# Two-layer transformer forward pass: causal attention and routed expert feed-forward

A Trainium2 kernel in raw Bass, and a series of changes to it. Each change is traced through the code, then its result is given.

Each of two layers normalises `xs`, projects queries, keys and values, runs causal attention in 8 steps of four heads, and adds an expert feed-forward over 16 units and 4 chunks of 512 tokens. TensorE transposes and multiplies into eight PSUM banks; ScalarE evacuates, splits and takes Exp; VectorE does statistics, maxima and residual adds; GPSIMD finishes splits and reciprocal deviations; the sync queue issues every DMA. Queries and keys are split into three bf16 parts, pass through six `hml` slots to DRAM, and come back stacked so that one matmul forms all partial products. Scores are computed query-major for the row maxima and again key-major, with the negated maximum as extra rows, for Exp. All order between engines comes from counting semaphores, each raised by the producing instruction or DMA.

## The inputs

The reference program's inputs, by name, type and shape:

~~~text
L0_attn_a_x: float32 [2, 1024, 256]
L0_attn_a_w_qkv: float32 [256, 288]
L0_attn_a_b_qkv: float32 [288]
L0_attn_a_w_fc: float32 [256, 256]
L0_attn_a_b_fc: float32 [256]
L0_attn_b_Wq: float32 [256, 256]
L0_attn_b_Wk: float32 [256, 256]
L0_attn_b_Wv: float32 [256, 256]
L0_attn_b_Wo: float32 [256, 256]
L0_ffn_w12: float32 [8, 256, 256]
L0_ffn_w3: float32 [8, 256, 128]
L0_ffn_router_w: float32 [8, 256]
L0_ffn_expert_bias: float32 [8]
L0_ffn_sw1: float32 [1024, 256]
L0_ffn_sw2: float32 [1024, 256]
L0_ffn_sw3: float32 [256, 1024]
~~~

## The kernel

This version passes the check below. Parts that the changes do not touch are left out, as marked.

~~~python
from contextlib import ExitStack
import numpy as np
import concourse.bass as bass
from concourse import mybir
F32 = mybir.dt.float32
F32R = mybir.dt.float32r
BF16 = mybir.dt.bfloat16
U16 = mybir.dt.uint16
U32 = mybir.dt.uint32
ACT = mybir.ActivationFunctionType
ALU = mybir.AluOpType
AX = mybir.AxisListType
NB, N, E = 2, 1024, 256
H, D = 16, 16
P = 128
T = NB * N
TT = T // P
CH = 512
NCH = T // CH
TC = CH // P
KE = E // P
G = H // 4
STEPS = NB * G
QT = N // P
HALF = QT // 2
NEXP = 8
UNITS = 16
FS = UNITS * NCH
EPS = 1e-5
NEG = -1e30
ROWS = 96
ALIBI = 6
PRODUCTS = [(0, 0), (1, 0), (2, 0), (0, 1), (1, 1), (0, 2)]
RUNS = [(0, 3), (3, 5), (5, 6)]
SBANKS = 3
KM_BANKS = (0, 1, 2)
SU_BANKS = (3, 6, 7)
# ... lines 38 to 46 left out
SU = score_units()
NSU = len(SU) + 1
QUADS = [(kt, part) for kt in range(QT) for part in range(kt // HALF, 2)]
PIECES = 4 * len(QUADS)
LAST_QUAD = (QUADS.index((HALF - 1, 0)), QUADS.index((QT - 1, 1)))
def queries(q):
    kt, part = QUADS[q]
    return max(CH * part, P * kt), CH * (part + 1)
# ... lines 55 to 74 left out
FC_BEHIND = {20 + 7 * t: t for t in range(4)}
PV_LAG = 2
PV_BEHIND = 1
INVERT_AT, DIVIDE_AT = (2, 20), (19, 33)
QKV = [[("kv", 0), ("q", 0), ("q", 1)],
       [("q", 0), ("q", 1), ("k", 0), ("k", 1), ("v", 0), ("v", 1)]]
SPLIT = [3, 4]
PBUFS = 6
def qkv_index(l, c, m):
    return (l and NCH * len(QKV[0])) + len(QKV[l]) * c + m
def split_index(l, c, m):
    return (l and NCH * SPLIT[0]) + SPLIT[l] * c + m
def turns(l, s):
    return (l and len(range(s % SBANKS, STEPS, SBANKS))), s // SBANKS + 1
def wait(eng, sem, count):
    if not isinstance(count, int) or count > 0:
        eng.wait_ge(sem, count)
def split_product(pe, out, terms):
    for n, (lh, ll, rh, rl) in enumerate(terms):
# ... lines 94 to 97 left out
def program(nc, x, w_a, b_a, fc_a, w_b, fc_b, w_units, router, ebias, iota, consts, slopes, krows, out):
# ... lines 99 to 103 left out
    q_parts = [nc.dram_tensor(f"q_parts{l}", (NB, 3, D, H, N), BF16).ap() for l in range(2)]
    inverses = nc.dram_tensor("inverses", (2 * STEPS, 2, 4, CH), F32).ap()
    k_parts = [nc.dram_tensor(f"k_parts{l}", (NB, 3, D, (1, H)[l], N), BF16).ap() for l in range(2)]
    with ExitStack() as ctx:
        def sb(name, shape, dt):
            return ctx.enter_context(nc.sbuf_tensor(name, shape, dt))
        def sem(name):
            return ctx.enter_context(nc.semaphore(name))
        xs = sb("xs", [P, TT, E], F32)
        st = sb("st", [P, TT, 6], F32)
        mv = sb("mv", [P, TT, 2], F32)
        ve = sb("ve", [P, TT], F32)
        rstd = sb("rstd", [P, TT], F32)
        zero = sb("zero", [P, 1], F32)
        mhalf = sb("mhalf", [P, TC], F32)
        cst = sb("cst", [P, 3, P], F32)
        ident = cst[:, 0, :]
        cstb = sb("cstb", [P, 3, P], BF16)
        identb, mask_q, mask_k = cstb[:, 0, :], cstb[:, 1, :], cstb[:, 2, :]
        bias_a = sb("bias_a", [P, 3], F32)
        wraw = sb("wraw", [P, KE, 768], F32)
        wp_h, wp_l = (sb(f"wp_{n}", [P, KE, 768], F32R) for n in "hl")
        wfc = sb("wfc", [P, G, E], F32)
        rt_h, rt_l = (sb(f"rt_{n}", [P, KE, P], F32R) for n in "hl")
        vp = sb("vp", [P, TT, H, 32], F32)
# ... lines 129 to 143 left out
        ctx.enter_context(nc.sbuf_tensor("arena", [P, base[-1] - nc.sbuf_base], mybir.dt.uint8))
# ... lines 145 to 167 left out
        st_ps = [ctx.enter_context(nc.psum_tensor(f"st_ps{n}", [P, N], F32)) for n in range(2)]
        o_ps = ctx.enter_context(nc.psum_tensor("o_ps", [P, N], F32))
        su_ps = [ctx.enter_context(nc.psum_tensor(f"su_ps{n}", [P, CH], F32)) for n in range(2)]
        bank = [st_ps[0][:, 0:CH], st_ps[0][:, CH:N], st_ps[1][:, 0:CH], st_ps[1][:, CH:N],
                o_ps[:, 0:CH], o_ps[:, CH:N], su_ps[0][:, :], su_ps[1][:, :]]
        x_in = [sem(f"x_in{c}") for c in range(NCH)]
        const_in, wraw_in, wfc_in, unit_in = sem("const_in"), sem("wraw_in"), sem("wfc_in"), [sem("unit_in0"), sem("unit_in1")]
        const_ready, w_split, unit_split, ones_set = sem("const_ready"), sem("w_split"), sem("unit_split"), sem("ones_set")
        ln_stats, ln_aggr, ln_var, ln_rstd, xn_done = (sem(n) for n in ("ln_stats", "ln_aggr", "ln_var", "ln_rstd", "xn_done"))
        tr_done, xth_done, xtl_done = sem("tr_done"), sem("xth_done"), sem("xtl_done")
        qkv_done, evac_done, vt_done, vc_done = sem("qkv_done"), sem("evac_done"), sem("vt_done"), sem("vc_done")
        high_done, rest_done, mid_done, parts_done = (sem(n) for n in ("high_done", "rest_done", "mid_done", "parts_done"))
        parts_out = [sem(f"parts_out{n}") for n in range(PBUFS)]
        stk_in = [sem(f"stk_in{n}") for n in range(SBANKS)]
        max_in = [sem(f"max_in{n}") for n in range(SBANKS)]
        keys_in = [sem("keys_in0"), sem("keys_in1")]
        su_ready, su_used, mc_done, nm_step, nm_done = (sem(n) for n in ("su_ready", "su_used", "mc_done", "nm_step", "nm_done"))
        st_ready, p_ready, pv_done, ou_done, inv_done, ot_done = (
            sem(n) for n in ("st_ready", "p_ready", "pv_done", "ou_done", "inv_done", "ot_done"))
        sums_in, inv_out, inv_in = sem("sums_in"), sem("inv_out"), sem("inv_in")
        fc_done, fc_added = sem("fc_done"), sem("fc_added")
        rt_done, sig_done, rtt_done, rt_used, rt_step, comb_done = (
            sem(n) for n in ("rt_done", "sig_done", "rtt_done", "rt_used", "rt_step", "comb_done"))
        g_ready, u_ready, silu_done, h_done, hh_done, hl_done, down_done, added = (
            sem(n) for n in ("g_ready", "u_ready", "silu_done", "h_done", "hh_done", "hl_done", "down_done", "added"))
        out_sent = sem("out_sent")
        def step_no(l, s):
            return STEPS * l + s
        def stk_count(l, s):
            before, own = turns(l, s)
            return 16 * (len(RUNS) * before + (len(RUNS), 2 * len(RUNS) + 1)[l] * own)
        def max_count(l, s):
            before, own = turns(l, s)
            return 16 * 3 * (before + own)
        def batch_parts_out(l, b, n):
            return 16 * len(range(n, split_index(l, NCH // NB * (b + 1), 0), PBUFS))
        block = ctx.enter_context(nc.Block())
        @block.sync
        def _(sp):
            for c in range(NCH):
                sp.dma_start(xs[:, TC * c:TC * c + TC, :], x_v[:, TC * c:TC * c + TC, :]).then_inc(x_in[c], 16)
                if c == 0:
                    sp.dma_start(cst[:, :, :], consts).then_inc(const_in, 16)
                    sp.dma_start(wraw[:, :, 0:3 * P], w_a_v).then_inc(wraw_in, 16)
            sp.dma_start(bias_a[:, :], b_a).then_inc(const_in, 16)
            sp.dma_start(ebb[:, :], ebias.partition_broadcast(P)).then_inc(const_in, 16)
            sp.dma_start(iota8[:, :], iota).then_inc(const_in, 16)
            sp.dma_start(wfc[:, :, :], fc_a).then_inc(wfc_in, 16)
            sp.wait_ge(w_split, 2)
            sp.dma_start(wraw[:, :, 0:P], router_v).then_inc(wraw_in, 16)
            def send_parts(l, c):
                for m in range(SPLIT[l]):
                    kind, mt = QKV[l][m]
                    n = split_index(l, c, m)
                    sp.wait_ge(parts_done, n + 1)
                    parts = q_parts if kind == "q" else k_parts
                    b, late = divmod(c, NCH // NB)
                    dst = parts[l][b].rearrange("t d h n -> (d h) t n")
                    rows = D if kind == "kv" else P
                    sp.dma_start(dst[rows * mt:rows * mt + rows, :, CH * late:CH * late + CH],
                                 hml[0:rows, n % PBUFS, :, :]).then_inc(parts_out[n % PBUFS], 16)
            def load_stack(l, s):
                b, g = divmod(s, G)
                r = s % SBANKS
                if s >= SBANKS:
                    sp.wait_ge(st_ready, PIECES * (step_no(l, s - SBANKS) + 1))
                for first, end in RUNS:
                    for stack, parts in ((qs, q_parts), (ks, k_parts))[:1 + l]:
                        if parts is q_parts:
                            src = parts[l][b, 0:end - first, :, 4 * g:4 * g + 4, :]
                        else:
                            pk = PRODUCTS[first][1]
                            src = parts[l][b, pk:pk + 1, :, 4 * g:4 * g + 4, :].to_broadcast([end - first, D, 4, N])
                        sp.dma_start(stack[D * first:D * end, r, :, :], src).then_inc(stk_in[r], 16)
                if l:
                    sp.dma_start(qs[ROWS:ROWS + ALIBI, r, :, :].bitcast(U16),
                                 slopes[:, 4 * g:4 * g + 4, :]).then_inc(stk_in[r], 16)
            def load_key_rows():
                sp.dma_start(ks[ROWS:ROWS + ALIBI + 3, :, :, :].rearrange("p r j n -> p (r j) n").bitcast(U16),
                             krows.unsqueeze(1).to_broadcast([ALIBI + 3, 4 * SBANKS, N])).then_inc(keys_in[0], 16)
            def load_keys(b):
                for first, end in RUNS:
                    pk = PRODUCTS[first][1]
                    sp.dma_start(ks[D * first:D * end, b, 0, :],
                                 k_parts[0][b, pk:pk + 1, :, 0, :].to_broadcast([end - first, D, N])).then_inc(keys_in[b], 16)
                sp.dma_start(ks[ROWS:ROWS + 3, b, 0, :].bitcast(U16), krows[ALIBI:, :]).then_inc(keys_in[b], 16)
            def send_maxima(l, s):
                r, S = s % SBANKS, step_no(l, s)
                sp.wait_ge(nm_done, S + 1)
                for part in range(3):
                    row = ROWS + l * ALIBI + part
                    sp.dma_start(qs[row:row + 1, r, :, :], nmx[:, S % 2, part, :]).then_inc(max_in[r], 16)
            def gather_sums(S, part):
                sp.wait_ge(ou_done, 2 * S + part + 1)
                sp.dma_start(sums[:, 0, part, :], ou[D:P:32, CH * part:CH * part + CH]).then_inc(sums_in, 16)
            def spread_inverses(S, part):
# ... lines 264 to 266 left out
                for j in range(4):
                    sp.dma_start(inv[32 * j:32 * j + 32, CH * part:CH * part + CH],
                                 inverses[S, part, j].partition_broadcast(32)).then_inc(inv_in, 16)
            def attention(l):
                if l:
                    sp.wait_ge(added, TC * FS)
                    load_key_rows()
                for c in range(NCH - 1):
                    send_parts(l, c)
                for b in range(NB):
                    for n in range(PBUFS):
                        sp.wait_ge(parts_out[n], batch_parts_out(l, b, n))
                    if l == 0:
                        load_keys(b)
                    if b == 0:
                        load_stack(l, 0)
                        send_parts(l, NCH - 1)
                        for s in range(1, SBANKS):
                            load_stack(l, s)
                if l == 0:
                    sp.wait_ge(w_split, 4)
                    sp.dma_start(wraw[:, :, :], w_b_v).then_inc(wraw_in, 16)
                send_maxima(l, 0)
                for s in range(STEPS):
                    S = step_no(l, s)
                    if s:
                        spread_inverses(S - 1, 0)
                        gather_sums(S - 1, 1)
                    if s >= 1 and s + 2 < STEPS:
                        load_stack(l, s + 2)
                    if s:
                        spread_inverses(S - 1, 1)
                    gather_sums(S, 0)
                    if s + 1 < STEPS:
                        send_maxima(l, s + 1)
                S = step_no(l, STEPS - 1)
                spread_inverses(S, 0)
                gather_sums(S, 1)
                spread_inverses(S, 1)
                if l == 0:
                    sp.wait_ge(fc_done, TT // 2)
                    sp.dma_start(wfc[:, :, :], fc_b).then_inc(wfc_in, 16)
            def experts(f):
                sp.wait_ge(st_ready, PIECES * STEPS * (f + 1))
                for u in range(2):
                    sp.dma_start(wr[:, u, :], w_units[u]).then_inc(unit_in[u], 16)
                with sp.Fori(1, UNITS // 2) as i:
                    for u in range(2):
                        sp.wait_ge(unit_split, 2 * (UNITS * f) + 4 * i + 2 * u - 2)
                        sp.dma_start(wr[:, u, :], w_units[2 * i + u]).then_inc(unit_in[u], 16)
# ... lines 317 to 322 left out
                sp.dma_start(out_v[:, TC * c:TC * c + TC, :], xs[:, TC * c:TC * c + TC, :]).then_inc(out_sent, 16)
            sp.wait_ge(out_sent, 16 * NCH)
        @block.gpsimd
        def _(pool):
            pool.memset(mhalf[:, :], -0.5).then_inc(ones_set, 1)
            pool.memset(zero[:, :], 0.0).then_inc(ones_set, 1)
            def rstds(p):
                for c in range(NCH):
                    t = slice(TC * c, TC * c + TC)
                    pool.wait_ge(ln_aggr, TT * p + TC * (c + 1))
                    pool.tensor_scalar(ve[:, t], mv[:, t, 1], EPS, None, ALU.add).then_inc(ln_var, 1)
                    pool.wait_ge(ln_var, NCH * p + c + 1)
                    pool.tensor_tensor(rstd[:, t], ve[:, t], mhalf[:, :], ALU.pow).then_inc(ln_rstd, 1)
            def last_parts(l):
                for y in range(split_index(l, 0, 0), split_index(l, NCH, 0)):
                    pool.wait_ge(mid_done, y + 1)
                    pool.tensor_tensor(hml[:, y % PBUFS, 2, :], yr[:, y % 2, :], hml[:, y % PBUFS, 1, :], ALU.subtract).then_inc(parts_done, 1)
            def split_weights(n, hi, lo, m):
                pool.wait_ge(wraw_in, 16 * (n + 1))
                pool.tensor_copy(hi, wraw[:, :, 0:m]).then_inc(w_split, 1)
                pool.wait_ge(w_split, 2 * n + 1)
                pool.tensor_tensor(lo, wraw[:, :, 0:m], hi.bitcast(F32), ALU.subtract).then_inc(w_split, 1)
            def split_unit(f, u, i):
                n = UNITS * f + 2 * i + u
                pool.wait_ge(unit_in[u], 16 * (UNITS // 2 * f + i + 1))
                if not isinstance(i, int):
                    pool.wait_ge(down_done, 4 * n - 4)
                pool.tensor_tensor(wu_h[:, u, :], wr[:, u, :], zero[:, :].to_broadcast([P, 768]), ALU.subtract).then_inc(unit_split, 1)
                pool.wait_ge(unit_split, 2 * n + 1)
                pool.tensor_tensor(wu_l[:, u, :], wr[:, u, :], wu_h[:, u, :].bitcast(F32), ALU.subtract).then_inc(unit_split, 1)
            def experts(f):
                for u in range(2):
                    split_unit(f, u, 0)
                with pool.Fori(1, UNITS // 2) as i:
                    for u in range(2):
                        split_unit(f, u, i)
            pool.wait_ge(ones_set, 4)
            split_weights(0, wp_h[:, :, 0:3 * P], wp_l[:, :, 0:3 * P], 3 * P)
            rstds(0)
            last_parts(0)
            split_weights(1, rt_h[:, :, :], rt_l[:, :, :], P)
            pool.wait_ge(qkv_done, NCH * len(QKV[0]))
            split_weights(2, wp_h[:, :, :], wp_l[:, :, :], 768)
            rstds(1)
            experts(0)
            rstds(2)
            last_parts(1)
            rstds(3)
            experts(1)
        @block.tensor
        def _(pe):
            def transpose_chunk(p, c):
                pe.wait_ge(xn_done, TT * p + TC * (c + 1))
                for k in range(KE):
                    n = KE * (NCH * p + c) + k
                    wait(pe, xtl_done, n - 3)
                    for t in range(TC):
                        last = pe.transpose(bank[n % 4][:, P * t:P * t + P], xn[:, c % 2, t, P * k:P * k + P], ident)
                    last.then_inc(tr_done, 1)
            def qkv(l):
                transpose_chunk(2 * l, 0)
                transpose_chunk(2 * l, 1)
                pe.wait_ge(w_split, 2 + 4 * l)
                if l:
                    pe.wait_ge(added, TC * FS)
                for c in range(NCH):
                    pe.wait_ge(xtl_done, KE * (NCH * 2 * l + c + 1))
                    tok = slice(CH * c, CH * c + CH)
                    for m, (kind, mt) in enumerate(QKV[l]):
                        n = qkv_index(l, c, m)
                        out_b = bank[4 + n % 4]
                        wait(pe, evac_done, n - 3)
                        if l == 0 and (n - 4) >= 0 and (n - 4) % 3 == 0:
                            pe.wait_ge(vc_done, (n - 4) // 3 + 1)
                        if kind == "v":
                            for t in range(2):
                                tt = TC * c + 2 * mt + t
                                ts = slice(P * tt, P * tt + P)
                                last = split_product(pe, out_b[:, E * t:E * t + E], [
                                    (xt_h[:, k, ts], xt_l[:, k, ts], wp_h[:, k, 2 * E:], wp_l[:, k, 2 * E:]) for k in range(KE)])
                        else:
                            col = P * (m if l == 0 else {"q": 0, "k": 2}[kind] + mt)
                            last = split_product(pe, out_b, [
                                (wp_h[:, k, col:col + P], wp_l[:, k, col:col + P], xt_h[:, k, tok], xt_l[:, k, tok])
                                for k in range(KE)])
                        last.then_inc(qkv_done, 1)
                    if l == 0:
                        n = qkv_index(l, c, 0)
                        pe.wait_ge(evac_done, n + 1)
                        for t in range(TC):
                            last = pe.transpose(bank[4 + n % 4][:, 32 * t:32 * t + 32],
                                                yb[0:32, split_index(l, c, 0) % 2, P * t:P * t + P], ident[0:32, 0:32])
                        last.then_inc(vt_done, 1)
                    if c + 2 < NCH:
                        transpose_chunk(2 * l, c + 2)
            def key_stack(l, s):
                return (lambda j: ks[:, s // G, 0, :]) if l == 0 else (lambda j: ks[:, s % SBANKS, j, :])
            def query_major(l, s, u):
                qt, half, j0, share, width, diagonal = SU[u]
                n = NSU * step_no(l, s) + u
                if u == 0:
                    pe.wait_ge(stk_in[s % SBANKS], stk_count(l, s))
                    if l == 0 and s == G:
                        pe.wait_ge(keys_in[1], 16 * (len(RUNS) + 1))
                out_b = bank[SU_BANKS[n % len(SU_BANKS)]]
                wait(pe, su_used, n - len(SU_BANKS) + 1)
                rows = ROWS + l * ALIBI
                for a in range(share):
# ... lines 431 to 434 left out
                    if diagonal:
                        last = pe.matmul(out_b[:, c0 + width - P:c0 + width], identb, mask_q, start=False, stop=True)
                last.then_inc(su_ready, 1)
            def transpose_maxima(l, s):
                S = step_no(l, s)
                n = NSU * S + NSU - 1
                pe.wait_ge(mc_done, S + 1)
                pe.wait_ge(su_used, n - len(SU_BANKS) + 1)
                pe.transpose(bank[SU_BANKS[n % len(SU_BANKS)]][0:32, 0:P], mc[:, S % 2, :, :].rearrange("p j t -> p (j t)"), ident).then_inc(su_ready, 1)
            def key_major(l, s, q, j):
                n = PIECES * step_no(l, s) + 4 * q + j
                if q == 0 and j == 0:
                    pe.wait_ge(max_in[s % SBANKS], max_count(l, s))
                wait(pe, p_ready, n - len(KM_BANKS) + 1)
                rows = ROWS + l * ALIBI + 3
                kt, part = QUADS[q]
                lo, hi = queries(q)
                diagonal = lo == P * kt
                last = pe.matmul(bank[KM_BANKS[n % len(KM_BANKS)]][:, lo - CH * part:hi - CH * part], key_stack(l, s)(j)[0:rows, P * kt:P * kt + P],
                                 qs[0:rows, s % SBANKS, j, lo:hi], start=True, stop=not diagonal)
                if diagonal:
                    last = pe.matmul(bank[KM_BANKS[n % len(KM_BANKS)]][:, lo - CH * part:lo - CH * part + P], identb, mask_k, start=False, stop=True)
                last.then_inc(st_ready, 1)
            def values(l, s, q):
                S = step_no(l, s)
                b, g = divmod(s, G)
                kt, part = QUADS[q]
                if kt == 0:
                    wait(pe, ou_done, 2 * S - 1 + part)
                pe.wait_ge(p_ready, PIECES * S + 4 * q + 4)
                lo, hi = queries(q)
                for j in range(4):
                    last = pe.matmul(o_ps[32 * j:32 * j + 32, lo:hi], vp[:, QT * b + kt, (4 * g + j) * l, :],
                                     pt[:, kt % 2, j, lo:hi], start=kt == 0,
                                     stop=kt == (QT if part else HALF) - 1)
                last.then_inc(pv_done, 1)
            def attention(l):
                pe.wait_ge(evac_done, qkv_index(l, NCH - 1, len(QKV[l]) - 1) + 1)
                if l == 0:
                    pe.wait_ge(vc_done, NCH)
                pe.wait_ge(keys_in[0], 16 * (len(RUNS) + 1 + l))
                for u in range(NSU - 1):
                    query_major(l, 0, u)
                transpose_maxima(l, 0)
                for ahead, u in UNITS_BEFORE:
                    query_major(l, ahead, u)
                for n in range(PIECES * STEPS):
                    s, piece = divmod(n, PIECES)
                    q, j = divmod(piece, 4)
                    key_major(l, s, q, j)
                    if j == PV_BEHIND and n // 4 >= PV_LAG:
                        values(l, *divmod(n // 4 - PV_LAG, len(QUADS)))
                    for ahead, u in UNITS_BEHIND[n]:
                        if u < len(SU):
                            query_major(l, ahead, u)
                        else:
                            transpose_maxima(l, ahead)
                    if s == STEPS - 1 and piece in FC_BEHIND:
                        output_projection(l, FC_BEHIND[piece])
                for q in range(len(QUADS) - PV_LAG, len(QUADS)):
                    values(l, STEPS - 1, q)
            def output_projection(l, tt):
                n, t = divmod(TT * l + tt, 2)
                if tt == 0:
                    pe.wait_ge(wfc_in, 16 * (l + 1))
                    pe.wait_ge(su_used, NSU * STEPS * (l + 1))
                if tt in (0, QT, QT + HALF):
                    pe.wait_ge(ot_done, 2 * STEPS * l + {0: 2 * G, QT: 2 * STEPS - 1, QT + HALF: 2 * STEPS}[tt])
                if t == 0 and tt >= 4:
                    pe.wait_ge(fc_added, n - 1)
# ... lines 505 to 507 left out
                if t:
                    last.then_inc(fc_done, 1)
            def route(f, c):
                if c == 0:
# ... lines 512 to 560 left out
            def experts(f):
                for e in range(8):
                    up(f, 0, e)
                    if e == 0:
                        pe.wait_ge(rt_used, NCH * (f + 1))
                    else:
                        down(f, 0, e - 1)
                with pe.Fori(1, UNITS // 2) as i:
                    for e in range(8):
                        up(f, i, e)
                        if e:
                            down(f, i, e - 1)
                        else:
                            down(f, i - 1, 7)
                down(f, UNITS // 2 - 1, 7)
# ... lines 576 to 583 left out
        def _(act):
# ... lines 585 to 589 left out
            def qkv(l):
                x_hi(2 * l, 0)
                x_hi(2 * l, 1)
                for c in range(NCH):
                    for m, (kind, mt) in enumerate(QKV[l]):
                        n = qkv_index(l, c, m)
                        act.wait_ge(qkv_done, n + 1)
                        src = bank[4 + n % 4]
                        if kind == "v":
                            tt = TC * c + 2 * mt
                            act.copy(vp[:, tt:tt + 2, :, 0:D], src.rearrange("p (t h d) -> p t h d", t=2, d=D)).then_inc(evac_done, 1)
                            continue
                        y = split_index(l, c, m)
                        bias = {"bias": bias_a[:, m:m + 1]} if l == 0 else {}
                        wait(act, parts_out[y % PBUFS], 16 * (y // PBUFS))
                        act.activation(hml[:, y % PBUFS, 0, :], src, ACT.Identity, **bias).then_inc(high_done, 1)
                        wait(act, rest_done, y - 1)
                        if l == 0 and m == 2:
                            act.wait_ge(vt_done, c + 1)
                        act.activation(yb[:, y % 2, :], src, ACT.Identity, **bias).then_inc(evac_done, 1)
                    if c + 2 < NCH:
                        x_hi(2 * l, c + 2)
            def attention(l):
                def take_output(S, part):
                    act.wait_ge(pv_done, len(QUADS) * S + 1 + LAST_QUAD[part])
                    wait(act, ot_done, 2 * S + part - 1)
                    act.copy(ou[:, CH * part:CH * part + CH], o_ps[:, CH * part:CH * part + CH]).then_inc(ou_done, 1)
                for s in range(STEPS):
                    S = step_no(l, s)
                    for n in range(PIECES):
                        q, j = divmod(n, 4)
                        kt, part = QUADS[q]
                        lo, hi = queries(q)
                        i = PIECES * S + n
                        act.wait_ge(st_ready, i + 1)
                        if last_quad(S, q) is not None:
                            act.wait_ge(pv_done, last_quad(S, q) + 1)
                        act.activation(pt[:, kt % 2, j, lo:hi], bank[KM_BANKS[i % len(KM_BANKS)]][:, lo - CH * part:hi - CH * part], ACT.Exp,
                                       scale=1 / np.sqrt(D)).then_inc(p_ready, 1)
                        if s and n == 4 * PV_LAG - 1:
                            take_output(S - 1, 1)
                        if n == 4 * (LAST_QUAD[0] + PV_LAG + 1) - 1:
                            take_output(S, 0)
                take_output(step_no(l, STEPS - 1), 1)
            def route(f):
                for c in range(NCH):
                    act.wait_ge(rt_done, NCH * f + c + 1)
                    act.activation(sg8[:, c, :], bank[4 + c][0:NEXP, :], ACT.Sigmoid).then_inc(sig_done, 1)
            def hidden(f, i, e):
                s = FS * f + 8 * i + e
                act.wait_ge(g_ready, s + 1)
                wait(act, h_done, s - 1)
                act.activation(sg[:, e % 2, :], bank[2 * (e % 2)], ACT.Silu).then_inc(silu_done, 1)
                act.wait_ge(h_done, s + 1)
                wait(act, down_done, s - 1)
                act.copy(hh[:, e % 2, :], hf[:, e % 2, :]).then_inc(hh_done, 1)
            def experts(f):
                for e in range(8):
                    hidden(f, 0, e)
                with act.Fori(1, UNITS // 2) as i:
                    for e in range(8):
                        hidden(f, i, e)
            act.wait_ge(const_in, 64)
            act.copy(cstb[:, :, :], cst[:, 0:3, :]).then_inc(const_ready, 1)
            act.wait_ge(const_ready, 1)
            act.copy(mc[:, 0, 0, 0:1], cst[:, 0, 0:1]).then_inc(const_ready, 2)
            for l in range(2):
                qkv(l)
                attention(l)
                for c in range(NCH):
                    x_hi(2 * l + 1, c)
                route(l)
                experts(l)
        @block.vector
        def _(dve):
            def stats(p, c):
                if p == 0:
                    dve.wait_ge(x_in[c], 16)
                elif p % 2:
                    dve.wait_ge(fc_added, TT // 2 * (p // 2) + 2 * (c + 1))
                else:
                    dve.wait_ge(added, TC * (FS * (p // 2) - NCH + c + 1))
                for t in range(TC * c, TC * c + TC):
                    dve.bn_stats(st[:, t, :], xs[:, t, :]).then_inc(ln_stats, 1)
                for t in range(TC * c, TC * c + TC):
                    dve.wait_ge(ln_stats, TT * p + t + 1)
                    dve.bn_aggr(mv[:, t, :], st[:, t, :]).then_inc(ln_aggr, 1)
            def normalise(p, c):
                dve.wait_ge(ln_rstd, NCH * p + c + 1)
                wait(dve, tr_done, KE * (NCH * p + c - 1))
                for t in range(TC):
                    tt = TC * c + t
                    dve.tensor_scalar(xn[:, c % 2, t, :], xs[:, tt, :], mv[:, tt, 0:1], rstd[:, tt:tt + 1],
                                      ALU.subtract, ALU.mult).then_inc(xn_done, 1)
            def lows(p, c):
                for k in range(KE):
                    n = KE * (NCH * p + c) + k
                    dve.wait_ge(xth_done, n + 1)
                    dve.tensor_tensor(xt_l[:, k, CH * c:CH * c + CH], bank[n % 4],
                                      xt_h[:, k, CH * c:CH * c + CH].bitcast(F32), ALU.subtract).then_inc(xtl_done, 1)
# ... lines 690 to 697 left out
            def split_chunk(l, c):
                for m in range(SPLIT[l]):
                    split(l, c, m)
                if l == 0:
                    n = qkv_index(l, c, 0)
                    dve.wait_ge(vt_done, c + 1)
                    dve.tensor_copy(vp[:, TC * c:TC * c + TC, 0, 0:D],
                                    bank[4 + n % 4][:, 0:32 * TC].rearrange("p (t m) -> p t m", m=32)[:, :, D:32]).then_inc(vc_done, 1)
            def qkv(l):
                p = 2 * l
                if l == 0:
                    stats(p, 0)
                    stats(p, 1)
                normalise(p, 0)
                stats(p, 2)
                normalise(p, 1)
                lows(p, 0)
                stats(p, 3)
                lows(p, 1)
                normalise(p, 2)
                split_chunk(l, 0)
                lows(p, 2)
                normalise(p, 3)
                split_chunk(l, 1)
                lows(p, 3)
                split_chunk(l, 2)
                split_chunk(l, 3)
            def maximum(l, s, u):
                qt, half, j0, share, width, _ = SU[u]
                S = step_no(l, s)
# ... lines 728 to 735 left out
            def maxima_parts(l, s):
                S = step_no(l, s)
                n = NSU * S + NSU - 1
                a = S % 2
                dve.wait_ge(su_used, n)
                dve.tensor_tensor(mc[:, a, :, HALF:QT], mab[:, a, 0, :, :], mab[:, a, 1, :, :], ALU.max).then_inc(mc_done, 1)
                dve.wait_ge(su_ready, n + 1)
                src = bank[SU_BANKS[n % len(SU_BANKS)]][0:32, 0:P]
                dve.tensor_scalar(nmx[:, a, 0, :], src, -1.0, None, ALU.mult).then_inc(nm_step, 1)
                dve.wait_ge(nm_step, 2 * S + 1)
                dve.scalar_tensor_tensor(nmr[:, :], src, -1.0, nmx[:, a, 0, :], ALU.mult, ALU.subtract).then_inc(su_used, 1)
# ... lines 747 to 759 left out
            def attention(l):
                for u in range(NSU - 1):
                    maximum(l, 0, u)
                maxima_parts(l, 0)
                for s in range(STEPS):
                    if s + 1 < STEPS:
                        for u in range(NSU - 1):
                            for part in range(2):
                                if s and u == INVERT_AT[part]:
                                    invert(step_no(l, s - 1), part)
                                if s and u == DIVIDE_AT[part]:
                                    divide(l, s - 1, part)
                            maximum(l, s + 1, u)
                        maxima_parts(l, s + 1)
                for part in range(2):
                    invert(step_no(l, STEPS - 2), part)
                    divide(l, STEPS - 2, part)
            def add_projection(l, q):
                n = TT // 2 * l + q
                dve.wait_ge(fc_done, n + 1)
                pair = xs[:, 2 * q:2 * q + 2, :].rearrange("p t e -> p (t e)")
                dve.tensor_tensor(pair, bank[6 + n % 2], pair, ALU.add).then_inc(fc_added, 1)
            def between(l):
                p = 2 * l + 1
# ... lines 784 to 807 left out
                for c in range(NCH):
                    dve.wait_ge(rtt_done, NCH * l + c + 1)
                    dve.tensor_copy(sc[:, TC * c:TC * c + TC, :], bank[4 + c][:, 0:TC * NEXP].rearrange("p (t e) -> p t e", e=NEXP)).then_inc(rt_used, 1)
            def route(f, stage):
                def shape(ap):
                    return ap.unsqueeze(2).to_broadcast([P, TT, NEXP])
                iota_b = iota8[:, :].unsqueeze(1).to_broadcast([P, TT, NEXP])
                done = f * (2 * TT + 8)
                if stage == 0:
                    dve.wait_ge(rt_used, NCH * (f + 1))
                    dve.tensor_tensor(sel[:, :, :], sc[:, :, :], ebb[:, :].unsqueeze(1).to_broadcast([P, TT, NEXP]), ALU.add).then_inc(rt_step, 1)
                if stage in (1, 2):
                    dve.wait_ge(rt_step, done + 1)
                    for t in range(TT // 2 * (stage - 1), TT // 2 * stage):
                        dve.max(top[:, t, :], sel[:, t, :]).then_inc(rt_step, 1)
                if stage in (3, 4):
# ... lines 824 to 839 left out
                if stage == 7:
                    dve.wait_ge(rt_step, done + 7 + 2 * TT)
                    dve.tensor_scalar(ssum[:, 1, :], ssum[:, 0, :], 1e-9, None, ALU.add).then_inc(rt_step, 1)
                    dve.wait_ge(rt_step, done + 8 + 2 * TT)
                    dve.reciprocal(ssum[:, 0, :], ssum[:, 1, :]).then_inc(comb_done, 1)
                    dve.wait_ge(comb_done, 2 * f + 1)
                    dve.tensor_tensor(comb[:, :, NEXP:UNITS], eq1[:, :, :], shape(ssum[:, 0, :]), ALU.mult).then_inc(comb_done, 1)
            def hidden(f, i, e):
                s = FS * f + 8 * i + e
                a = e % 2
                dve.wait_ge(silu_done, s + 1)
                dve.wait_ge(u_ready, s + 1)
                wait(dve, hl_done, s - 1)
                dve.tensor_tensor(hf[:, a, :], bank[2 * a + 1], sg[:, a, :], ALU.mult).then_inc(h_done, 1)
                dve.wait_ge(hh_done, s + 1)
                dve.tensor_tensor(hl[:, a, :], hf[:, a, :], hh[:, a, :].bitcast(F32), ALU.subtract).then_inc(hl_done, 1)
            def add(f, i, e):
                s = FS * f + 8 * i + e
                u, c = divmod(e, NCH)
                dve.wait_ge(down_done, s + 1)
                wait(dve, added, TC * (s - NCH + 1))
                for t in range(TC):
                    tt = TC * c + t
                    col = 2 * i + u
                    dve.scalar_tensor_tensor(xs[:, tt, :], bank[4 + 2 * (e % 2) + t // 2][:, E * (t % 2):E * (t % 2) + E],
                                             comb[:, tt, bass.ds(col, 1)], xs[:, tt, :], ALU.mult, ALU.add).then_inc(added, 1)
            def experts(f):
                for e in range(8):
                    hidden(f, 0, e)
                    if e:
                        add(f, 0, e - 1)
                    route(f, e)
                last = UNITS // 2 - 1
                with dve.Fori(1, last) as i:
                    for e in range(8):
                        hidden(f, i, e)
                        if e:
                            add(f, i, e - 1)
                        else:
                            add(f, i - 1, 7)
                for e in range(8):
                    hidden(f, last, e)
                    add(f, last if e else last - 1, (e - 1) % 8)
                    if f == 0 and e in (6, 7):
                        stats(2, e - 6)
                add(f, UNITS // 2 - 1, 7)
            dve.memset(vp[:, :, :, :], 1.0).then_inc(ones_set, 1)
            dve.memset(comb[:, :, :], 1.0).then_inc(ones_set, 1)
            dve.wait_ge(const_in, 64)
            for l in range(2):
                qkv(l)
                attention(l)
                between(l)
                experts(l)
def parts_of(a):
    found = []
    for _ in range(3):
        bits = a.astype(np.float32).view(np.uint32) & 0xFFFF0000
        found.append((bits >> 16).astype(np.uint16))
        a = a - bits.view(np.float32)
    return found
def shape_constants():
    p = np.arange(P)
    c = np.zeros((P, 3, P), np.float32)
    c[p, 0, p] = 1
    c[:, 1, :] = np.where(p[None, :] > p[:, None], NEG, 0)
    c[:, 2, :] = np.where(p[:, None] > p[None, :], NEG, 0)
    slope = (0.5 ** (np.arange(1, H + 1, dtype=np.float32) * 8.0 / H)).astype(np.float32)
    s = np.stack(parts_of(4 * slope) * 2)
    slopes = np.ascontiguousarray(np.broadcast_to(s[:, :, None], (ALIBI, H, N)))
    n = np.arange(N, dtype=np.float32)
    high = parts_of(np.floor(n / 8) * 8)[0]
    low = parts_of(n % 8)[0]
    one = parts_of(np.ones(N, np.float32))[0]
    krows = np.stack([high] * 3 + [low] * 3 + [one] * 3)
    iota = np.ascontiguousarray(np.broadcast_to(np.arange(NEXP, dtype=np.float32), (P, NEXP)))
    return c, slopes, krows, iota
def kernel(**inputs):
    import concourse.bacc as bacc
    from concourse.bass_utils import run_bass_kernel_spmd
    def get(name):
        return np.asarray(inputs["L0_" + name])
    w_qkv, b_qkv = get("attn_a_w_qkv"), get("attn_a_b_qkv")
    def by_dim(w):
        return w.reshape(-1, H, D).transpose(0, 2, 1).reshape(w.shape)
    w_a = np.concatenate([w_qkv[:, E:], w_qkv[:, :P - 2 * D], by_dim(w_qkv[:, :E])], 1)
    b_a = np.concatenate([b_qkv[E:], b_qkv[:P - 2 * D], by_dim(b_qkv[:E])]).reshape(3, P).T
    def padded_fc(w, bias=None):
        a = np.zeros((4, 32, G, E), w.dtype)
        a[:, :D] = w.reshape(G, 4, D, E).transpose(1, 2, 0, 3)
        if bias is not None:
            a[0, D, 0] = bias
        return a.reshape(P, G, E)
# ... lines 933 to 937 left out
    def unit_weights(gate, upw, down):
        def rows(w):
            return w.T.reshape(KE, P, P).transpose(1, 0, 2).reshape(P, E)
        return np.concatenate([rows(gate), rows(upw), down.T], 1)
# ... lines 942 to 952 left out
    args = [nc.dram_tensor(k, v.shape, mybir.dt.from_np(v.dtype), kind="ExternalInput").ap() for k, v in arrays.items()]
    args.append(nc.dram_tensor("out_dram", (NB, N, E), F32, kind="ExternalOutput").ap())
# ... lines 955 to 958 left out
~~~

## The check

Each version is built for the chip and then run in the instruction-level simulator with its race detector on. The run must end, and the outputs must be finite and agree with the reference within bounds. A version can fail by a data race (a PSUM bank conflict among them), a semaphore race, a deadlock, NaN or inf, wrong values, a read of memory that it has not written, or a refusal by the build. The simulator fills memory that was never written with NaN and refuses most reads of bytes that still belong to an earlier tile.

## Change 1, to the kernel above

~~~diff
--- before.py
+++ after.py
@@ -79,6 +79,7 @@
 QKV = [[("kv", 0), ("q", 0), ("q", 1)],
        [("q", 0), ("q", 1), ("k", 0), ("k", 1), ("v", 0), ("v", 1)]]
 SPLIT = [3, 4]
+STATS_AT = (5, 7)
 PBUFS = 6
 def qkv_index(l, c, m):
     return (l and NCH * len(QKV[0])) + len(QKV[l]) * c + m
@@ -171,6 +172,7 @@
         bank = [st_ps[0][:, 0:CH], st_ps[0][:, CH:N], st_ps[1][:, 0:CH], st_ps[1][:, CH:N],
                 o_ps[:, 0:CH], o_ps[:, CH:N], su_ps[0][:, :], su_ps[1][:, :]]
         x_in = [sem(f"x_in{c}") for c in range(NCH)]
+        bias_in, router_in = sem("bias_in"), sem("router_in")
         const_in, wraw_in, wfc_in, unit_in = sem("const_in"), sem("wraw_in"), sem("wfc_in"), [sem("unit_in0"), sem("unit_in1")]
         const_ready, w_split, unit_split, ones_set = sem("const_ready"), sem("w_split"), sem("unit_split"), sem("ones_set")
         ln_stats, ln_aggr, ln_var, ln_rstd, xn_done = (sem(n) for n in ("ln_stats", "ln_aggr", "ln_var", "ln_rstd", "xn_done"))
@@ -209,9 +211,9 @@
                 if c == 0:
                     sp.dma_start(cst[:, :, :], consts).then_inc(const_in, 16)
                     sp.dma_start(wraw[:, :, 0:3 * P], w_a_v).then_inc(wraw_in, 16)
-            sp.dma_start(bias_a[:, :], b_a).then_inc(const_in, 16)
-            sp.dma_start(ebb[:, :], ebias.partition_broadcast(P)).then_inc(const_in, 16)
-            sp.dma_start(iota8[:, :], iota).then_inc(const_in, 16)
+                    sp.dma_start(bias_a[:, :], b_a).then_inc(bias_in, 16)
+            sp.dma_start(ebb[:, :], ebias.partition_broadcast(P)).then_inc(router_in, 16)
+            sp.dma_start(iota8[:, :], iota).then_inc(router_in, 16)
             sp.dma_start(wfc[:, :, :], fc_a).then_inc(wfc_in, 16)
             sp.wait_ge(w_split, 2)
             sp.dma_start(wraw[:, :, 0:P], router_v).then_inc(wraw_in, 16)
@@ -271,16 +273,16 @@
                 if l:
                     sp.wait_ge(added, TC * FS)
                     load_key_rows()
-                for c in range(NCH - 1):
-                    send_parts(l, c)
                 for b in range(NB):
+                    for c in range(NCH // NB * b, NCH // NB * (b + 1)):
+                        send_parts(l, c)
                     for n in range(PBUFS):
                         sp.wait_ge(parts_out[n], batch_parts_out(l, b, n))
                     if l == 0:
                         load_keys(b)
                     if b == 0:
                         load_stack(l, 0)
-                        send_parts(l, NCH - 1)
+                    else:
                         for s in range(1, SBANKS):
                             load_stack(l, s)
                 if l == 0:
@@ -326,8 +328,9 @@
         def _(pool):
             pool.memset(mhalf[:, :], -0.5).then_inc(ones_set, 1)
             pool.memset(zero[:, :], 0.0).then_inc(ones_set, 1)
-            def rstds(p):
-                for c in range(NCH):
+            pool.memset(comb[:, :, :], 1.0).then_inc(ones_set, 1)
+            def rstds(p, first=0, end=NCH):
+                for c in range(first, end):
                     t = slice(TC * c, TC * c + TC)
                     pool.wait_ge(ln_aggr, TT * p + TC * (c + 1))
                     pool.tensor_scalar(ve[:, t], mv[:, t, 1], EPS, None, ALU.add).then_inc(ln_var, 1)
@@ -338,8 +341,9 @@
                     pool.wait_ge(mid_done, y + 1)
                     pool.tensor_tensor(hml[:, y % PBUFS, 2, :], yr[:, y % 2, :], hml[:, y % PBUFS, 1, :], ALU.subtract).then_inc(parts_done, 1)
             def split_weights(n, hi, lo, m):
-                pool.wait_ge(wraw_in, 16 * (n + 1))
-                pool.tensor_copy(hi, wraw[:, :, 0:m]).then_inc(w_split, 1)
+                if n:
+                    pool.wait_ge(wraw_in, 16 * (n + 1))
+                    pool.tensor_copy(hi, wraw[:, :, 0:m]).then_inc(w_split, 1)
                 pool.wait_ge(w_split, 2 * n + 1)
                 pool.tensor_tensor(lo, wraw[:, :, 0:m], hi.bitcast(F32), ALU.subtract).then_inc(w_split, 1)
             def split_unit(f, u, i):
@@ -649,10 +653,16 @@
                 with act.Fori(1, UNITS // 2) as i:
                     for e in range(8):
                         hidden(f, i, e)
-            act.wait_ge(const_in, 64)
+            act.wait_ge(ones_set, 3)
+            act.activation(vp[:, :, :, :].rearrange("p t h d -> p (t h d)"), mhalf[:, 0:1].to_broadcast([P, TT * H * 32]),
+                           ACT.Identity, scale=-2.0).then_inc(ones_set, 1)
+            act.wait_ge(const_in, 16)
             act.copy(cstb[:, :, :], cst[:, 0:3, :]).then_inc(const_ready, 1)
             act.wait_ge(const_ready, 1)
             act.copy(mc[:, 0, 0, 0:1], cst[:, 0, 0:1]).then_inc(const_ready, 2)
+            act.wait_ge(wraw_in, 16)
+            act.copy(wp_h[:, :, 0:3 * P], wraw[:, :, 0:3 * P]).then_inc(w_split, 1)
+            act.wait_ge(bias_in, 16)
             for l in range(2):
                 qkv(l)
                 attention(l)
@@ -708,7 +718,7 @@
                 if l == 0:
                     stats(p, 0)
                     stats(p, 1)
-                normalise(p, 0)
+                    normalise(p, 0)
                 stats(p, 2)
                 normalise(p, 1)
                 lows(p, 0)
@@ -814,6 +824,7 @@
                 iota_b = iota8[:, :].unsqueeze(1).to_broadcast([P, TT, NEXP])
                 done = f * (2 * TT + 8)
                 if stage == 0:
+                    dve.wait_ge(router_in, 32)
                     dve.wait_ge(rt_used, NCH * (f + 1))
                     dve.tensor_tensor(sel[:, :, :], sc[:, :, :], ebb[:, :].unsqueeze(1).to_broadcast([P, TT, NEXP]), ALU.add).then_inc(rt_step, 1)
                 if stage in (1, 2):
@@ -880,12 +891,11 @@
                 for e in range(8):
                     hidden(f, last, e)
                     add(f, last if e else last - 1, (e - 1) % 8)
-                    if f == 0 and e in (6, 7):
-                        stats(2, e - 6)
+                    if f == 0 and e in STATS_AT:
+                        stats(2, STATS_AT.index(e))
+                if f == 0:
+                    normalise(2, 0)
                 add(f, UNITS // 2 - 1, 7)
-            dve.memset(vp[:, :, :, :], 1.0).then_inc(ones_set, 1)
-            dve.memset(comb[:, :, :], 1.0).then_inc(ones_set, 1)
-            dve.wait_ge(const_in, 64)
             for l in range(2):
                 qkv(l)
                 attention(l)
~~~

This change splits the constant loads over `const_in`, `bias_in` and `router_in`, hands the `vp` and `comb` fills and the first high weight split to other engines, batches `send_parts`, and moves `stats` and `normalise(2, 0)` earlier. Two things are to be checked: whether every reader of `cst`, `bias_a`, `ebb` and `iota8` follows its load, and whether `normalise(2, 0)` gets final `xs`, `ln_rstd` and a free `xn` half.

`const_in` now counts one load, `cst`, and ScalarE runs `act.wait_ge(const_in, 16)` before copying it. TensorE reads `cst` as `ident` behind `xn_done`, which needs `ln_rstd`. GPSIMD reaches `rstds(0)` only after `split_weights(0, ...)` has seen `w_split` at 1, raised by ScalarE's `wp_h` copy behind its `const_in` wait. ScalarE reads `bias_a` after `act.wait_ge(bias_in, 16)`. `ebb` and `iota8` bring `router_in` to 32, and VectorE waits for 32 in `route` stage 0. Each reader follows its load.

`stats(2, 0)` stands at e = 5, after the add of step 60, and waits for `added` at 4 × 61 = 244. Chunk 0 is added to at e = 0 and 4 only, so its `xs` is final.

`normalise(2, 0)` waits for `ln_rstd` 9, the first of `rstds(2)`, which needs `ln_aggr` 36 = 32 + 4. GPSIMD's `experts(0)` ahead of it needs no more than `down_done` 56. The wait for `tr_done` 14 covers pass 1's chunk 2, the last reader of `xn` half 0. `qkv(1)` skips `normalise(p, 0)`, so pass 2's chunk 0 is normalised once.

Verdict: it passes the check.

Result: the version passed the check.

## Change 2, to the kernel above

~~~diff
--- before.py
+++ after.py
@@ -215,6 +215,8 @@
             sp.dma_start(wfc[:, :, :], fc_a).then_inc(wfc_in, 16)
             sp.wait_ge(w_split, 2)
             sp.dma_start(wraw[:, :, 0:P], router_v).then_inc(wraw_in, 16)
+            sp.wait_ge(w_split, 4)
+            sp.dma_start(wraw[:, :, :], w_b_v).then_inc(wraw_in, 16)
             def send_parts(l, c):
                 for m in range(SPLIT[l]):
                     kind, mt = QKV[l][m]
@@ -283,9 +285,6 @@
                         send_parts(l, NCH - 1)
                         for s in range(1, SBANKS):
                             load_stack(l, s)
-                if l == 0:
-                    sp.wait_ge(w_split, 4)
-                    sp.dma_start(wraw[:, :, :], w_b_v).then_inc(wraw_in, 16)
                 send_maxima(l, 0)
                 for s in range(STEPS):
                     S = step_no(l, s)
~~~

This change moves the wait for `w_split` to reach 4 and the load of `w_b_v` into `wraw` from `attention(0)` to just behind the opening loads of the sync queue, ahead of `send_parts`. Two things are to be checked: whether the router weights in `wraw` have been fully read when the load begins, and whether `w_split` can reach 4 without any part having left `hml`.

`split_weights(1, ...)` reads the router weights in `wraw` twice. Its `tensor_copy` raises `w_split` to 3; its subtraction waits for 3 and raises it to 4. A load behind `sp.wait_ge(w_split, 4)` therefore overwrites nothing unread, and as the third load on `wraw_in` it supplies the 48 that `split_weights(2, ...)` expects.

That count of 4 comes from GPSIMD, whose program puts `last_parts(0)` before `split_weights(1, ...)`. `last_parts(0)` needs `mid_done` to go from 1 up to 12, one count for each of 3 × 4 parts. The parts share six `hml` slots. Parts 0 to 5 fill them; for part 6 ScalarE runs `wait(act, parts_out[y % PBUFS], 16 * (y // PBUFS))`, which asks for `parts_out[0]` at 16.

The first `send_parts` DMA would supply it, but it now stands behind the sync queue's wait. So ScalarE halts with `evac_done` at 6, and TensorE waits for 7 to transpose chunk 2's `yb`. Part 6 never reaches `split`, GPSIMD halts at `mid_done` 7, and `w_split` stays at 2. The sync queue waits for GPSIMD, GPSIMD for ScalarE's part, and ScalarE for the sync queue: a deadlock.

Verdict: it deadlocks.

Result: the version deadlocked.

~~~text
DeadlockException: Deadlock detected!
simulate(): machine quiescent with 23 timeline(s) still parked — deadlock:
  core 0 I-1054: parked on DeviceAcquire { device: Engine { engine: PE, component: WAIT_STAGE }, role: OTHER, parts: DeviceParts { mask: 65535, mode: 0 } }
  core 0 I-1054: parked on SemWait { wait: SyncWait { sync_type: semaphore, id: 122, ant_name: Some("evac_done"), wait_mode: sem_ge_imm, wait_value: Some(7), wait_reg: None }, receive_overhead_ns: 29 }
  core 0 I-1055: parked on DeviceAcquire { device: Engine { engine: PE, component: WAIT_STAGE }, role: OTHER, parts: DeviceParts { mask: 65535, mode: 0 } }
  core 0 I-1056: parked on DeviceAcquire { device: Engine { engine: PE, component: WAIT_STAGE }, role: OTHER, parts: DeviceParts { mask: 65535, mode: 0 } }
[cut]
~~~

## Change 3, on top of change 1

~~~diff
--- before.py
+++ after.py
@@ -117,10 +117,10 @@
         rstd = sb("rstd", [P, TT], F32)
         zero = sb("zero", [P, 1], F32)
         mhalf = sb("mhalf", [P, TC], F32)
-        cst = sb("cst", [P, 3, P], F32)
+        cst = sb("cst", [P, 2, P], F32)
         ident = cst[:, 0, :]
-        cstb = sb("cstb", [P, 3, P], BF16)
-        identb, mask_q, mask_k = cstb[:, 0, :], cstb[:, 1, :], cstb[:, 2, :]
+        cstb = sb("cstb", [P, 2, P], BF16)
+        identb, mask_q = cstb[:, 0, :], cstb[:, 1, :]
         bias_a = sb("bias_a", [P, 3], F32)
         wraw = sb("wraw", [P, KE, 768], F32)
         wp_h, wp_l = (sb(f"wp_{n}", [P, KE, 768], F32R) for n in "hl")
@@ -186,6 +186,7 @@
         su_ready, su_used, mc_done, nm_step, nm_done = (sem(n) for n in ("su_ready", "su_used", "mc_done", "nm_step", "nm_done"))
         st_ready, p_ready, pv_done, ou_done, inv_done, ot_done = (
             sem(n) for n in ("st_ready", "p_ready", "pv_done", "ou_done", "inv_done", "ot_done"))
+        masked = sem("masked")
         sums_in, inv_out, inv_in = sem("sums_in"), sem("inv_out"), sem("inv_in")
         fc_done, fc_added = sem("fc_done"), sem("fc_added")
         rt_done, sig_done, rtt_done, rt_used, rt_step, comb_done = (
@@ -340,6 +341,13 @@
                 for y in range(split_index(l, 0, 0), split_index(l, NCH, 0)):
                     pool.wait_ge(mid_done, y + 1)
                     pool.tensor_tensor(hml[:, y % PBUFS, 2, :], yr[:, y % 2, :], hml[:, y % PBUFS, 1, :], ALU.subtract).then_inc(parts_done, 1)
+            def mask_keys(l):
+                for s in range(STEPS):
+                    for kt in range(QT):
+                        pool.wait_ge(p_ready, PIECES * step_no(l, s) + 4 * QUADS.index((kt, kt // HALF)) + 4)
+                        diagonal = pt[:, kt % 2, :, P * kt:P * kt + P]
+                        pool.affine_select(out=diagonal, in_=diagonal, pattern=[[0, 4], [1, P]], compare_op=ALU.is_ge,
+                                           fill=0.0, base=0, channel_multiplier=-1).then_inc(masked, 1)
             def split_weights(n, hi, lo, m):
                 if n:
                     pool.wait_ge(wraw_in, 16 * (n + 1))
@@ -360,17 +368,20 @@
                 with pool.Fori(1, UNITS // 2) as i:
                     for u in range(2):
                         split_unit(f, u, i)
-            pool.wait_ge(ones_set, 4)
+            pool.wait_ge(ones_set, 3)
+            rstds(0, 0, 1)
             split_weights(0, wp_h[:, :, 0:3 * P], wp_l[:, :, 0:3 * P], 3 * P)
-            rstds(0)
+            rstds(0, 1)
             last_parts(0)
             split_weights(1, rt_h[:, :, :], rt_l[:, :, :], P)
             pool.wait_ge(qkv_done, NCH * len(QKV[0]))
             split_weights(2, wp_h[:, :, :], wp_l[:, :, :], 768)
+            mask_keys(0)
             rstds(1)
             experts(0)
             rstds(2)
             last_parts(1)
+            mask_keys(1)
             rstds(3)
             experts(1)
         @block.tensor
@@ -453,12 +464,8 @@
                 rows = ROWS + l * ALIBI + 3
                 kt, part = QUADS[q]
                 lo, hi = queries(q)
-                diagonal = lo == P * kt
-                last = pe.matmul(bank[KM_BANKS[n % len(KM_BANKS)]][:, lo - CH * part:hi - CH * part], key_stack(l, s)(j)[0:rows, P * kt:P * kt + P],
-                                 qs[0:rows, s % SBANKS, j, lo:hi], start=True, stop=not diagonal)
-                if diagonal:
-                    last = pe.matmul(bank[KM_BANKS[n % len(KM_BANKS)]][:, lo - CH * part:lo - CH * part + P], identb, mask_k, start=False, stop=True)
-                last.then_inc(st_ready, 1)
+                pe.matmul(bank[KM_BANKS[n % len(KM_BANKS)]][:, lo - CH * part:hi - CH * part], key_stack(l, s)(j)[0:rows, P * kt:P * kt + P],
+                          qs[0:rows, s % SBANKS, j, lo:hi], start=True, stop=True).then_inc(st_ready, 1)
             def values(l, s, q):
                 S = step_no(l, s)
                 b, g = divmod(s, G)
@@ -466,6 +473,8 @@
                 if kt == 0:
                     wait(pe, ou_done, 2 * S - 1 + part)
                 pe.wait_ge(p_ready, PIECES * S + 4 * q + 4)
+                if part == kt // HALF:
+                    pe.wait_ge(masked, QT * S + kt + 1)
                 lo, hi = queries(q)
                 for j in range(4):
                     last = pe.matmul(o_ps[32 * j:32 * j + 32, lo:hi], vp[:, QT * b + kt, (4 * g + j) * l, :],
@@ -657,7 +666,7 @@
             act.activation(vp[:, :, :, :].rearrange("p t h d -> p (t h d)"), mhalf[:, 0:1].to_broadcast([P, TT * H * 32]),
                            ACT.Identity, scale=-2.0).then_inc(ones_set, 1)
             act.wait_ge(const_in, 16)
-            act.copy(cstb[:, :, :], cst[:, 0:3, :]).then_inc(const_ready, 1)
+            act.copy(cstb[:, :, :], cst[:, 0:2, :]).then_inc(const_ready, 1)
             act.wait_ge(const_ready, 1)
             act.copy(mc[:, 0, 0, 0:1], cst[:, 0, 0:1]).then_inc(const_ready, 2)
             act.wait_ge(wraw_in, 16)
@@ -910,10 +919,9 @@
     return found
 def shape_constants():
     p = np.arange(P)
-    c = np.zeros((P, 3, P), np.float32)
+    c = np.zeros((P, 2, P), np.float32)
     c[p, 0, p] = 1
     c[:, 1, :] = np.where(p[None, :] > p[:, None], NEG, 0)
-    c[:, 2, :] = np.where(p[:, None] > p[None, :], NEG, 0)
     slope = (0.5 ** (np.arange(1, H + 1, dtype=np.float32) * 8.0 / H)).astype(np.float32)
     s = np.stack(parts_of(4 * slope) * 2)
     slopes = np.ascontiguousarray(np.broadcast_to(s[:, :, None], (ALIBI, H, N)))
~~~

This change replaces the key-major `mask_k` matmul with an `affine_select` on `pt` after Exp, counted by `masked`, and lets GPSIMD run the first `rstds` once `ones_set` is 3. Two things are to be checked: whether each diagonal block of `pt` is masked after its Exp and before `values` reads it, and whether `affine_select` leaves exact zeros for later keys, whatever Exp wrote there.

ScalarE raises `p_ready` once per Exp. GPSIMD waits for `PIECES * step_no(l, s) + 4 * QUADS.index((kt, kt // HALF)) + 4`, which is all four heads of the quad holding the diagonal, then raises `masked`. `values` waits for `masked` at `QT * S + kt + 1` for that same quad; the other part of a `kt` holds no diagonal column. The order holds.

`affine_select` keeps an element where query column minus key partition is at least 0 and writes `fill=0.0` elsewhere, so `values` would read zeros for later keys. Exp, however, now runs on unmasked scores. The maximum subtracted comes from `query_major`, which still adds `mask_q`, so it covers no later key.

In layer 1 head 0 has slope 0.5 ** 0.5 = 0.707, and 4 × slope × 0.25 adds 0.707 per key position. At S = 8, quad 0, j = 0, in `bank[0]` of `st_ps0`, pairs 126 and 127 apart start from 89.1 and 89.8, before a content term of either sign. fp32 ends at e^88.7, so Exp writes inf. `affine_select` would later overwrite those elements with 0.0, but Exp's inf has already broken the check's rule.

Verdict: it produces NaN or inf.

Result: the version produced NaN or inf.

~~~text
NonfiniteError: dt.float32@st_ps0_set:[[1024, 128], [1, 512]]_acted has 7 nonfinite elements, 0.01068115234375%
~~~
